# A change to a kernel

A Trainium2 kernel in raw Bass. Each change is traced through the code before it is run; then its result is given, and at the end why.

## The inputs

From the reference program:

~~~python
kernel_name = 'mk_xattn_ffn_d1_seqx_r2_3bbf11'
~~~

The reference program's inputs, by name, type and shape:

~~~text
x: float32 [8, 512, 512]
ctx_1024: float32 [8, 512, 512]
mask_BxS2_bf1: bool [8, 512]
L0_xattn_Wq: float32 [512, 512]
L0_xattn_bq: float32 [512]
L0_xattn_Wk: float32 [512, 512]
L0_xattn_bk: float32 [512]
L0_xattn_Wv: float32 [512, 512]
L0_xattn_bv: float32 [512]
L0_xattn_Wo: float32 [512, 512]
L0_xattn_bo: float32 [512]
L0_ffn_Ws: float32 [512, 8]
L0_ffn_bs: float32 [8]
L0_ffn_W1: float32 [8, 512, 2048]
L0_ffn_b1: float32 [8, 2048]
L0_ffn_W2: float32 [8, 2048, 512]
L0_ffn_b2: float32 [8, 512]
~~~

## The kernel

This version passes the check below. Parts that the changes do not touch are left out, as marked.

~~~python
import itertools
from contextlib import ExitStack
import concourse.bass as bass
from concourse import mybir
F32 = mybir.dt.float32
F32R = mybir.dt.float32r
BF16 = mybir.dt.bfloat16
F16 = mybir.dt.float16
I32 = mybir.dt.int32
U8 = mybir.dt.uint8
ALU = mybir.AluOpType
ACT = mybir.ActivationFunctionType
AX = mybir.AxisListType
P = 128
QUAD = 32
BANK = 512
MASKED = 2.0 ** 100
B, S, D = 8, 512, 512
H, DH = 16, 32
E, F = 8, 2048
N = B * S
K = N // E
DC = D // P
TB = S // P
KT = S // P
NT = N // P
HG = P // DH
GB = H // HG
NG = B * GB
NGEN = 8
NX = 4
NST = 3
NP_ = 10
PAIR = 2
NPAIR = KT // PAIR
NSTAT = 4
NSCORE = NG * KT * HG
AHEAD = 6
ROW_MASK, ROWS_MAX, ROWS_ALL = 3 * DH, 3 * DH + 1, 3 * DH + 3
SCALE = float(DH) ** -0.5
EPS = 1e-5
def raw(ap):
    return ap.bitcast(F32)
class Waiter:
    def __init__(self, engine):
        self.engine = engine
        self.passed = {}
    def wait_ge(self, sem, value):
        if self.passed.get(id(sem), 0) < value:
            self.engine.wait_ge(sem, value)
            self.passed[id(sem)] = value
class Part:
    def __init__(self, engine, step, at, cost, after, line, takes, frees):
        self.engine, self.step, self.at = engine, step, at
        self.busy, self.seen, self.moving = cost if len(cost) == 3 else (*cost, 0.0)
        self.after, self.line = after, line
        self.takes, self.frees = takes, frees
        self.ready = None
class Plan:
    def __init__(self, agenda):
        self.agenda = agenda
        self.parts = {}
        self.lines = {}
    def add(self, engine, step, at, after=(), line=None, takes=None, frees=None, cost=None):
        line = (engine, line or step[0])
        part = Part(engine, step, at + LAG.get(line, 0), cost or COST[engine][step[0]], after, line, takes, frees)
        self.parts[(engine,) + step] = part
        self.lines.setdefault(line, []).append(part)
    def run(self):
# ... lines 70 to 79 left out
        def startable(part):
# ... lines 81 to 88 left out
            if part.takes:
# ... lines 90 to 93 left out
                if kind in HELD:
                    n = taken[kind] - HELD[kind]
                    if n >= len(returned[kind]):
                        return None
                    if n >= 0:
# ... lines 99 to 104 left out
        moved = 0.0
        left = len(self.parts)
        while left:
            best = None
            for engine in a.order:
                able = []
                for line in lines_of[engine]:
                    if head[line] < len(self.lines[line]):
                        part = self.lines[line][head[line]]
                        start = startable(part)
# ... lines 115 to 161 left out
    def add(self, *step):
        self.steps.append(step)
# ... lines 164 to 176 left out
    def give_bank(self, key, i):
        self.bank[key] = (i, self.bank_uses[i], self.bank_fills[i])
        self.bank_uses[i] += 1
        if key[0] != "att":
            self.bank_fills[i] += 1
    def take_bank(self, key):
        i = next(k for k in self.bank_order if k not in self.bank_open)
        self.bank_order.remove(i)
        self.bank_order.append(i)
        if i in self.bank_late:
            self.flush()
        self.give_bank(key, i)
        return i
    def put_late(self, key, step):
        self.bank_late[self.bank[key][0]] = step
        self.later.append(step)
    def take_slot(self, key):
        i = self.slot_turn % NX
        self.slot_turn += 1
        self.slot[key] = i
        self.slot_before[key] = self.slot_holder[i]
        self.slot_holder[i] = key
        self.slot_loads[i] += 1
        self.load_no[key] = self.slot_loads[i]
        if key[0] == "residual":
            self.residuals[i] += 1
            self.residual_no[key[1:]] = self.residuals[i]
    def take_ln(self, key):
        self.ln_turn[key] = self.ln_turns
        self.ln_turns += 1
    def load(self, kind, b, t):
        self.add("first", kind, t)
        self.slot["load", kind, b, t] = t
    def stats(self, b, t):
        self.take_ln(("x", b, t))
        self.add("stats", b, t)
    def project(self, w, g, i):
        key = ("proj", w, g)
        if i == 0:
            self.bank_open.add(self.take_bank(key))
        self.add("proj", w, g, i)
        if i == DC - 1:
            bank = self.bank[key][0]
            self.bank_open.discard(bank)
            self.bank_order.remove(bank)
            self.bank_order.append(bank)
            self.put_late(key, ("proj_lo", w, g))
    def with_bank(self, *step):
        self.take_bank(step)
        self.add(*step)
    def max_of(self, g, h, t):
        key = ("max", g, h, t)
        self.with_bank(*key)
        self.put_late(key, ("sum", g, h, t))
    def max_rows(self, g):
        self.with_bank("rows", g)
        self.put_late(("rows", g), ("rows_lo", g))
# ... lines 234 to 313 left out
ENGINES = ("pe", "act", "dve", "pool", "sync")
COST = {
# ... lines 316 to 333 left out
UNDER_WAY, POOL_WAKE = 0.63, 0.52
STATISTICS = (1.020, 1.10)
LOOK = 0.03531
HELD = {"max": 3, "score": 2}
LAG = {
# ... lines 339 to 346 left out
K_AT = ((-0.90864, 0.55258), (0.61054, 0.66684), (0.32282, 0.60109), (-0.16392, -0.06662))
Q_AT = ((0.57995, 0.61005), (0.66339, 1.0318), (0.59153, 0.6359), (-0.0893, 0.59079))
MAX_AT = ((-0.55297, 0.64095), (0.29419, 0.38826), (-0.12355, 0.53628), (-0.0328, 0.05514))
ROWS_AT, RECIP_AT, RDEN_AT, OSPLIT_AT, ATT_AT = -10.45384, 13.14954, 1.23202, -19.1984, 0.75786
SPAN = {
# ... lines 352 to 356 left out
def spread(span, k, n):
    return span[0] + (span[1] - span[0]) * (k + 0.5) / n
# ... lines 359 to 362 left out
    def tile_at(kind, b, t):
        group, *span = SPAN[kind]
        return GB * b + group + spread(span, t, TB)
# ... lines 366 to 372 left out
    def slot_done(key):
        was, *at = a.slot_before[key]
        if was == "wo":
            return [("act", "wsplit", "o", at[0]), ("dve", "wsplit", "o", at[0])]
        if was == "load" and at[0] == "c":
            return [("act", "csplit", *at[1:]), ("dve", "csplit_lo", *at[1:])]
        if was == "load":
            return [("pe", "turn", *at[1:])]
        if was == "residual":
            return [("pe", "route", *at), ("sync", "x1_norm", *at)]
        return []
# ... lines 384 to 390 left out
    def ln_done(key):
        n = lns.index(key) - NSTAT
        if n < 0:
            return []
        was, *at = lns[n]
        return [("dve", "norm" if was == "x" else "x1_norm", *at)]
# ... lines 397 to 402 left out
        i, before = g - 2, (g - 2) % GB
# ... lines 404 to 458 left out
            def at(kind):
                return tile_at(kind, b, t)
# ... lines 461 to 475 left out
            def at(kind):
                return tile_at(kind, b, t)
# ... lines 478 to 517 left out
def attention_moe_kernel(nc, x, ctx_T, mask, Wq, bq, Wk, bk, Wv, bv, Wo, bo,
                         Ws, bs, W1, b1_T, W2, b2, out, hn_rows, mask_rows, qk_rows):
    ROW = hn_rows.shape[1]
    assert x.shape == (B, S, D) and ctx_T.shape == (B, D, S) and W1.shape == (E, D, F)
    x_tok = x.rearrange("b s d -> (b s) d")
    out_tok = out.rearrange("b s d -> (b s) d")
    W_IN = {"q": Wq, "k": Wk, "v": Wv}
    agenda = attention_agenda()
    with ExitStack() as top:
        def sem(name):
            return top.enter_context(nc.semaphore(name))
        def sb(scope, name, shape, dt=F32):
            return scope.enter_context(nc.sbuf_tensor(name, shape, dt))
        ps_gen = [top.enter_context(nc.psum_tensor(f"ps_gen{i}", [P, BANK], F32)) for i in range(NGEN)]
# ... lines 532 to 576 left out
        FB = 2 * P
        NPIECE = F // FB
        NF = F // P
        TT = K // P
        PIECES = E * NPIECE
        NR = 3
        A_N, B_N = QUAD, K // QUAD
        TOK0 = N // 2
        FIRST, REST = (0, 1), tuple(range(2, E))
        BITS = {FIRST: 3, REST: 2}
        SHIFTS = {g: list(range(30 - BITS[g], -1, -BITS[g])) for g in (FIRST, REST)}
# ... lines 588 to 596 left out
        after = sb(p3, "after", [P, P], BF16)
        tok = sb(p3, "tok", [P, NT], F16)
        dig_a = sb(p3, "dig_a", [P, A_N], F16)
        dig_b = sb(p3, "dig_b", [P, B_N], F16)
        count_of = sb(p3, "count_of", [P, 8], I32)
        shift_of = {g: sb(p3, f"shift_of{len(g)}", [P, len(SHIFTS[g])], I32) for g in (FIRST, REST)}
        sb(p3, "pad4", [P, 96])
        offsets = {g: sb(p3, f"offsets{len(g)}", [P, len(SHIFTS[g]), 1 << BITS[g]], I32) for g in (FIRST, REST)}
        hT = [[sb(p3, f"hT_{k}{i}", [P, DC, K], F32R) for k in ("hi", "lo")] for i in range(2)]
        gel = [sb(p3, f"gel{i}", [P, K]) for i in range(2)]
# ... lines 607 to 623 left out
        low_i = sb(p3, "low_i", [P, E, NT], I32)
        high_i = sb(p3, "high_i", [P, E, NT], I32)
        low_h = sb(p3, "low_h", [P, E, NT], F16)
        high_h = sb(p3, "high_h", [P, E, NT], F16)
        hot_a = sb(p3, "hot_a", [P, NT * 2 * A_N], F16)
        hot_b = sb(p3, "hot_b", [P, NT * 2 * B_N], F16)
        gelu_seen = sb(p3, "gelu_seen", [P, 1])
        p3.close()
# ... lines 632 to 668 left out
        s_probs_store = sem("s_probs_store")
        s_tables, s_offsets, s_sel = sem("s_tables"), sem("s_offsets"), sem("s_sel")
        s_asked, s_counted = sem("s_asked"), sem("s_counted")
        s_marked, s_totalled, s_totals, s_ranked = sem("s_marked"), sem("s_totalled"), sem("s_totals"), sem("s_ranked")
        s_hot, s_listed, s_idx = sem("s_hot"), sem("s_listed"), sem("s_idx")
        s_w1_in = [sem(f"s_w1_in{i}") for i in range(NR)]
        s_w2_in = [sem(f"s_w2_in{i}") for i in range(NR)]
# ... lines 676 to 684 left out
        def ps(*key):
            return ps_gen[agenda.bank[key][0]]
        def full(*key):
            i, _, fill = agenda.bank[key]
            return s_full[i], fill + 1
        def drained(*key):
            i, use, _ = agenda.bank[key]
            return s_drained[i], use + 1
        def free(*key):
            i, use, _ = agenda.bank[key]
            return s_drained[i], use
        def full_sem(*key):
            return s_full[agenda.bank[key][0]]
        def drained_sem(*key):
            return s_drained[agenda.bank[key][0]]
        W_NO = {"k": 0, "q": 4, "v": 8, "o": 12}
        def tile_in(kind, b, t):
            slot = agenda.slot["load", kind, b, t]
            return v_sb[:, slot, :] if (kind, b) == ("c", 0) else x_in[slot][:, :]
        def tile_landed(kind, b, t):
            if b == 0:
                return s_first_in[kind][t], 16
            key = ("load", kind, b, t)
            return s_x_in[agenda.slot[key]], 16 * agenda.load_no[key]
        def residual_slot(b, t):
            return agenda.slot["residual", b, t]
        def hn_tile(b, t):
            if b == B - 1 and t < TB - 2:
                return p_ring[t][:, :]
            if (b, t) == (B - 1, TB - 2):
                return bo_b[:, :]
            if (b, t) == (B - 1, TB - 1):
                return hnT[:, :, :].rearrange("p c t -> p (c t)")
            return x_in[residual_slot(b, t)][:, :]
        def normalised(b, t):
            return drained("out", b, t) if b == B - 1 else (s_norm_x1, b * TB + t + 1)
        def stage_of(w, c):
            if w == "o":
                return x_in[agenda.slot["wo", c]]
            return p_ring[(W_NO[w] + c) % NP_]
        def staged(w, c):
            if w == "o":
                return s_x_in[agenda.slot["wo", c]], 16 * agenda.load_no["wo", c]
            n = W_NO[w] + c
            return s_w_in[n % NP_], 16 * (n // NP_ + 1)
        def stat_slot(key):
            return agenda.ln_turn[key] % NSTAT
        def mask_rows_put(g):
            return len({i // GB for i in range(g % NST, g + 1, NST)})
        def hnT_of(n):
            return hnT if n < NT - TB else v_sb[:, n - (NT - TB), :].rearrange("p (c t) -> p c t", c=DC)
        def wide_rt(t):
            return t[:, :].rearrange("p (t a) -> p t a", a=1).to_broadcast([P, TB, E])
        PICKS = 7
        PICK_ROWS = {"k": ((0, 1), (2,)), "q": ((0, 2), (1,))}
        picks = qst[2][:, :, :].rearrange("p a (h r d) -> p a h r d", r=HG, d=DH)
        def pick(w, part, h):
            return qst[2][:, 2 * "kq".index(w) + part, h * P:(h + 1) * P]
        def picked_all():
            return full("pick", "q", HG - 1)
        def stacked(g):
            return g // NST + (1 if g % NST else 0)
        def stack_of(w, g):
            return (qst if w == "q" else kst)[g % NST]
        def bias_of(w, g):
            b, c4 = divmod(g, GB)
            return bias_q[:, b, c4:c4 + 1] if w == "q" else bias_cols[:, DC + c4:DC + c4 + 1]
        def kept(w, g, part):
            return qk_rows["qk".index(w), g % 2, part]
        def kept_rows(w, g, part):
            return kept(w, g, part).rearrange("(h d) s -> d h s", d=DH)
        x1_stored = [(s_x1_store[i], 16 * agenda.residuals[i]) for i in range(NX)]
        hn_stored = [(s_hn_store[i], 16 * agenda.residuals[i]) for i in range(NX)] + [(s_probs_store, 16 * B)]
        projections_done = [full("proj", "q", NG - 1), full("proj", "k", NG - 1), full("v", B - 1, TB - 1)]
        def round_at(i):
            return i - 2 if 2 <= i < 2 + len(SHIFTS[REST]) else None
        MARK_AT = 2 + len(SHIFTS[REST])
        HOT_AT = {0: (1,), MARK_AT + 3: (2, 3), MARK_AT + 7: (4, 5), MARK_AT + 11: (6, 7)}
        def rounds_before(group):
            return 0 if group == FIRST else len(SHIFTS[FIRST])
        def pairs_of(group):
            return [(e0, e0 + 1) for e0 in group[::2]]
        def listed_before(exps):
            return {0: 0, 1: 1, 2: 2, 4: 3, 6: 4}[exps[0]]
        EARLY = 2
        def w1_landed(n):
            return s_w1_in[n % NR], 16 * (n // NR + 1)
        def w2_landed(n):
            return s_w2_in[n % NR], 16 * (n // NR + 1)
        def w1_split(n):
            return (s_split_early, 2 * n + 1) if n < EARLY else (s_split, 4 * (n - EARLY) + 2)
        def w2_split(n):
            return (s_split_early, 2 * n + 2) if n < EARLY else (s_split, 4 * (n - EARLY) + 4)
        order = [(ex, j) for ex in range(E) for j in range(NF)]
        TAIL = 4
        BODY = len(order) - TAIL
        def gel_of(m):
            return gel_tail[m - BODY - 2] if m >= BODY + 2 else gel_s[m % 2]
        def three(psum, pairs, e):
            n = len(pairs)
            for i, ((wh, wl), (mh, ml)) in enumerate(pairs):
                e.matmul(psum, lhsT=wh, rhs=mh, start=(i == 0), stop=False)
                e.matmul(psum, lhsT=wh, rhs=ml, start=False, stop=False)
                last = e.matmul(psum, lhsT=wl, rhs=mh, start=False, stop=(i == n - 1))
            return last
        def sync_program(e):
            on = Waiter(e)
            def load_piece(n):
                ex, j = divmod(n, NPIECE)
                r = n % NR
                if n >= NR:
                    on.wait_ge(*w2_split(n - NR))
                e.dma_start(w1_raw[r][:, :, :], W1[ex, :, j * FB:(j + 1) * FB].rearrange("(c p) f -> p c f", p=P)
                            ).then_inc(s_w1_in[r], 16)
                e.dma_start(w2_raw[r][:, :, :], W2[ex, j * FB:(j + 1) * FB, :].rearrange("(c p) d -> p c d", p=P)
                            ).then_inc(s_w2_in[r], 16)
            def load_b2(ex):
                k = ex % 2
                if ex >= 2:
                    on.wait_ge(s_yb, TT * (ex - 1))
                e.dma_start(b2_b[k][:, :], b2[ex:ex + 1, :].to_broadcast([P, D])).then_inc(s_b2[k], 16)
            for kind, *at in agenda.order["sync"]:
                if kind == "first":
# ... lines 808 to 810 left out
                elif kind == "small":
                    e.dma_start(ws_sb[:, :, 0:E], Ws.rearrange("(c p) n -> p c n", p=P)).then_inc(s_small_in, 16)
                    e.dma_start(bs_b[:, :], bs.rearrange("(a n) -> a n", a=1).to_broadcast([P, E])).then_inc(s_small_in, 16)
                    e.dma_start(bo_b[:, :], bo.rearrange("(a n) -> a n", a=1).to_broadcast([P, D])).then_inc(s_small_in, 16)
                elif kind == "bias_in":
                    for n, v in enumerate((bq, bk, bv)):
# ... lines 817 to 841 left out
                elif kind == "mask_row":
# ... lines 843 to 846 left out
                    if g >= NST:
                        on.wait_ge(*full("score", g - NST, KT - 1, HG - 1))
                    src = raw(mask_rows[b:b + 1, :]).rearrange("p (a n) -> p a n", a=1).to_broadcast([1, HG, S])
                    e.dma_start(raw(kst[k][ROW_MASK:ROW_MASK + 1, :, :]), src).then_inc(s_mask_row[k], 16)
                elif kind == "rows_out":
# ... lines 852 to 912 left out
        def gpsimd_program(e):
            on = Waiter(e)
            def rsqrt(key):
                turn, i = agenda.ln_turn[key], stat_slot(key)
                on.wait_ge(s_ident, 3)
                on.wait_ge(s_ln, 3 * turn + 3)
                e.tensor_tensor(rstd[i][:, :], rstd[i][:, :], half[:, :], ALU.pow).then_inc(s_rstd, 1)
# ... lines 920 to 939 left out
            for kind, *at in agenda.order["pool"]:
# ... lines 941 to 990 left out
                elif kind == "recip":
# ... lines 992 to 996 left out
                    e.tensor_copy(rden_wide[:, :, :].rearrange("p t (h d) -> p t h d", d=DH),
                                  rden[:, :].rearrange("p (h t d) -> p t h d", t=TB, d=1).to_broadcast([P, TB, HG, DH])
                                  ).then_inc(s_rden_wide, 1)
                elif kind == "add_bias":
                    b, t = at
                    xs = residual_slot(b, t)
                    on.wait_ge(s_small_in, 16 * 3)
                    on.wait_ge(s_x_in[xs], 16 * agenda.load_no["residual", b, t])
                    e.tensor_tensor(x_in[xs][:, :], x_in[xs][:, :], bo_b[:, :], ALU.add).then_inc(s_x1, 1)
                elif kind == "out":
                    rsqrt(("x1", *at))
                elif kind == "tables":
                    for s, value in projections_done:
                        on.wait_ge(s, value)
                    n = 0
                    def made(instruction):
                        nonlocal n
                        n += 1
                        instruction.then_inc(s_tables, 1)
                        on.wait_ge(s_tables, n)
                    made(e.iota(count_of[:, :], pattern=[[1, 8]], base=0, channel_multiplier=0))
                    for group in (FIRST, REST):
                        made(e.iota(shift_of[group][:, :], pattern=[[-BITS[group], len(SHIFTS[group])]], base=SHIFTS[group][0],
                                    channel_multiplier=0))
                    made(e.iota(tok[:, :], pattern=[[P, NT]], base=-TOK0, channel_multiplier=1, allow_small_or_imprecise_dtypes=True))
                    made(e.iota(dig_a[:, :], pattern=[[1, A_N]], base=0, channel_multiplier=0, allow_small_or_imprecise_dtypes=True))
                    made(e.iota(dig_b[:, :], pattern=[[1, B_N]], base=0, channel_multiplier=0, allow_small_or_imprecise_dtypes=True))
                    made(e.memset(ones_h[:, :], 1.0))
                    made(e.affine_select(out=tri[:, :], in_=ones_h[:, :], compare_op=ALU.is_ge, fill=0.0,
                                         base=0, pattern=[[1, P]], channel_multiplier=-1))
                    made(e.memset(after[:, :], 0.0))
                    for n4 in range(4):
                        c = slice(n4 * NT, (n4 + 1) * NT)
                        made(e.affine_select(out=after[c, c], in_=ones_h[c, c], compare_op=ALU.is_gt, fill=0.0,
                                             base=0, pattern=[[1, NT]], channel_multiplier=-1))
                    for n2 in range(2):
                        made(e.memset(after[2 * n2 * NT:(2 * n2 + 1) * NT, (2 * n2 + 1) * NT:(2 * n2 + 2) * NT], 1.0))
                    assert n == TABLES
            def gather(ex):
                for tt in range(TT):
                    slot = (ex % 2) * TT + tt
                    if ex >= 2:
                        on.wait_ge(s_y, TT * (ex - 2) + tt + 1)
                    on.wait_ge(s_idx, TT * (ex + 1))
                    for s, value in hn_stored:
                        on.wait_ge(s, value)
                    e.indirect_dma_start(rows[slot][:, :], None, hn_rows[:, :],
                                         bass.IndirectOffsetOnAxis(ap=idx[:, ex, tt:tt + 1], axis=0)).then_inc(s_rows[slot], 16)
            gather(0)
            gather(1)
            for s, value in x1_stored:
                on.wait_ge(s, value)
            for ex in range(E):
                for tt in range(TT):
                    if ex < E - 1:
                        on.wait_ge(s_y, TT * ex + tt + 1)
                    else:
                        on.wait_ge(s_yb, TT * ex + tt + 1)
                    for other in range(TT):
                        if ex > 0:
                            on.wait_ge(s_add[other], 16 * ex)
                    where = bass.IndirectOffsetOnAxis(ap=idx[:, ex, tt:tt + 1], axis=0)
                    if ex < E - 1:
                        e.indirect_dma_start(out_tok, where, y_out[tt][:, :], None, compute_op=ALU.add).then_inc(s_add[tt], 16)
                    else:
                        e.indirect_dma_start(out_tok, where, y_out[tt][:, :], None).then_inc(s_add[tt], 16)
                if ex + 2 < E:
                    gather(ex + 2)
                if ex == E - 2:
                    for tt in range(TT):
                        on.wait_ge(s_idx, TT * E)
                        on.wait_ge(s_y, TT * (E - 1))
                        for other in range(TT):
                            on.wait_ge(s_add[other], 16 * (E - 1))
                        e.indirect_dma_start(y_sb[tt][:, :], None, out_tok,
                                             bass.IndirectOffsetOnAxis(ap=idx[:, E - 1, tt:tt + 1], axis=0)).then_inc(s_sum_in[tt], 16)
            for tt in range(TT):
                on.wait_ge(s_add[tt], 16 * E)
        def scalar_program(e):
# ... lines 1076 to 1175 left out
            def rows_hi(ex, tt):
                r = ex * TT + tt
                on.wait_ge(s_tr, r + 1)
                if ex >= 2:
                    on.wait_ge(s_up, NF * (ex - 1))
                e.activation(hT[ex % 2][0][:, :, tt * P:(tt + 1) * P], ps_tr[r % 2 if ex == 0 else 0][:, :].rearrange("p (c t) -> p c t", c=DC),
                             ACT.Copy).then_inc(s_hT_hi, 1)
            def gelu(m):
                k = m % 2
                bias = b1_cols[:, m:m + 1]
                on.wait_ge(s_b1_in, 16)
                on.wait_ge(s_up, m + 1)
                if m >= BODY + 2:
                    on.wait_ge(s_gel_lo, m - 1)
                elif m >= 2:
                    on.wait_ge(s_down, m - 1)
                e.activation(gel[k][:, :], ps_up[k][:, :], ACT.Gelu_apprx_tanh, bias=bias).then_inc(s_gelu, 1)
                e.activation(gel_of(m)[0][:, :], ps_up[k][:, :], ACT.Gelu_apprx_tanh, bias=bias).then_inc(s_gelu, 1)
# ... lines 1194 to 1196 left out
            for i, (ex, j) in enumerate(order):
                if i + 1 < len(order):
                    gelu(i + 1)
                if i == BODY - TT - 1:
# ... lines 1201 to 1214 left out
        def vector_program(e):
            on = Waiter(e)
            def statistics(key, src):
                turn, i = agenda.ln_turn[key], stat_slot(key)
                e.bn_stats(stat[i][:, :], src).then_inc(s_ln, 1)
                on.wait_ge(s_ln, 3 * turn + 1)
                e.bn_aggr(mv[i][:, :], stat[i][:, :]).then_inc(s_ln, 1)
                on.wait_ge(s_ln, 3 * turn + 2)
                e.tensor_scalar(rstd[i][:, :], mv[i][:, 1:2], EPS, None, ALU.add).then_inc(s_ln, 1)
            def normalise(key, tile, done, dst=None):
                turn, i = agenda.ln_turn[key], stat_slot(key)
                on.wait_ge(s_rstd, turn + 1)
                e.tensor_scalar(tile if dst is None else dst, tile, mv[i][:, 0:1], rstd[i][:, 0:1], ALU.subtract, ALU.mult).then_inc(done, 1)
            for kind, *at in agenda.order["dve"]:
                if kind == "stats":
# ... lines 1230 to 1235 left out
                elif kind == "turn_lo":
# ... lines 1237 to 1241 left out
                    e.scalar_tensor_tensor(lo[:, :, cols], ps("turn", b, t)[:, :].rearrange("p (c t) -> p c t", c=DC), keep[:, b:b + 1],
                                           raw(hi[:, :, cols]), ALU.mult, ALU.subtract).then_inc(drained_sem("turn", b, t), 1)
                elif kind == "csplit_lo":
                    b, c = at
                    on.wait_ge(s_c_hi, b * DC + c + 1)
                    e.tensor_tensor(cT[1][:, c, :], tile_in("c", b, c), raw(cT[0][:, c, :]), ALU.subtract).then_inc(s_c_lo, 1)
                elif kind == "tables":
                    on.wait_ge(s_tables, TABLES)
                    for group in (FIRST, REST):
                        n, width = len(SHIFTS[group]), 1 << BITS[group]
                        e.tensor_tensor(offsets[group][:, :, :],
                                        count_of[:, 0:width].rearrange("p (k j) -> p k j", k=1).to_broadcast([P, n, width]),
                                        shift_of[group][:, :].rearrange("p (k j) -> p k j", j=1).to_broadcast([P, n, width]),
                                        ALU.logical_shift_left).then_inc(s_offsets, 1)
                elif kind == "mask":
# ... lines 1257 to 1259 left out
                    on.wait_ge(s_any, 2)
                    e.tensor_scalar(mask_any[:, 1:2], mask_any[:, 0:1], -MASKED, None, ALU.mult).then_inc(s_any, 1)
                    on.wait_ge(s_ident, 2)
                    e.tensor_scalar(mask_diag, ident[0:B, 0:B], mask_any[:, 0:1], None, ALU.mult).then_inc(s_any, 1)
                    on.wait_ge(s_any, 3)
                    e.tensor_scalar(mask_neg, mask_u8, 1.0, mask_any[:, 1:2], ALU.subtract, ALU.mult).then_inc(s_mask, 1)
                elif kind == "scale":
                    on.wait_ge(*full("scale"))
                    e.tensor_copy(keep[:, :], ps("scale")[:, 0:B]).then_inc(drained_sem("scale"), 1)
                elif kind == "bias":
                    on.wait_ge(*full("bias"))
                    e.tensor_copy(bias_cols[:, DC:3 * DC], ps("bias")[:, DC:3 * DC])
                    e.tensor_scalar(bias_cols[:, 0:DC], ps("bias")[:, 0:DC], -SCALE, None, ALU.mult).then_inc(drained_sem("bias"), 1)
                    on.wait_ge(*drained("bias"))
                    on.wait_ge(*drained("scale"))
                    e.tensor_tensor(bias_q[:, :, :], bias_cols[:, 0:DC].rearrange("p (b c) -> p b c", b=1).to_broadcast([P, B, DC]),
                                    keep[:, :].rearrange("p (b c) -> p b c", c=1).to_broadcast([P, B, DC]), ALU.mult).then_inc(s_any, 1)
                elif kind == "wsplit":
                    w, c = at
# ... lines 1279 to 1282 left out
                    e.scalar_tensor_tensor(w_lo[w][:, c, :], stage_of(w, c)[:, :], -SCALE if w == "q" else 1.0, raw(w_hi[w][:, c, :]),
                                           ALU.mult, ALU.subtract).then_inc(s_w_lo, 1)
                elif kind == "proj_lo":
                    w, g = at
# ... lines 1287 to 1307 left out
                elif kind == "rows_lo":
# ... lines 1309 to 1312 left out
                    e.scalar_tensor_tensor(max_rows[1], ps("rows", g)[0:HG * TB, 0:P], -1.0, raw(max_rows[0]),
                                           ALU.mult, ALU.subtract).then_inc(drained_sem("rows", g), 1)
                elif kind == "recip":
                    g, = at
# ... lines 1317 to 1328 left out
                elif kind == "divide":
# ... lines 1330 to 1332 left out
                    on.wait_ge(*drained("rden", g))
                    e.tensor_tensor(att_n[:, :], ps("att", g)[:, :], att_n[:, :], ALU.mult).then_inc(drained_sem("att", g), 1)
                elif kind == "v":
                    b, t = at
# ... lines 1337 to 1402 left out
                elif kind == "choice":
# ... lines 1404 to 1409 left out
                    on.wait_ge(s_lg, 9 * b + 8)
                    e.tensor_tensor(v, v, wide_rt(rt_sum), ALU.mult).then_inc(s_lg, 1)
            n_sel = 0
            def mark():
                nonlocal n_sel
                n_sel += 1
                return s_sel, 1
            def start_search():
                e.memset(thr[:, :], 0).then_inc(*mark())
            def ask(group, k):
                ne, nc_ = len(group), 1 << BITS[group]
                if k == 0:
                    e.memset(cnt[:, :], float(K)).then_inc(*mark())
                cand_v = cand[:, 0:ne * nc_].rearrange("p (e j) -> p e j", j=nc_)
                ind_v = ind[:, 0:NT * ne * (nc_ - 1)].rearrange("p (t e j) -> p t e j", e=ne, j=nc_ - 1)
                on.wait_ge(s_offsets, 2)
                on.wait_ge(s_sel, n_sel)
                e.tensor_tensor(cand_v, offsets[group][:, k:k + 1, :].to_broadcast([P, ne, nc_]),
                                thr[:, group[0]:group[0] + ne].rearrange("p (e a) -> p e a", a=1).to_broadcast([P, ne, nc_]),
                                ALU.bitwise_or).then_inc(*mark())
                on.wait_ge(s_sel, n_sel)
                e.tensor_tensor(ind_v, probs[:, :, group[0]:group[0] + ne].rearrange("p t (e a) -> p t e a", a=1)
                                .to_broadcast([P, NT, ne, nc_ - 1]),
                                cand_v.bitcast(F32)[:, :, 1:nc_].rearrange("p (a e) j -> p a e j", a=1)
                                .to_broadcast([P, NT, ne, nc_ - 1]), ALU.is_ge).then_inc(*(mark() if group == REST else (s_asked, 1)))
                if group == REST:
                    n = ne * (nc_ - 1)
                    on.wait_ge(s_sel, n_sel)
                    e.tensor_tensor(ind[:, 0:NT // 2 * n], ind[:, 0:NT // 2 * n], ind[:, NT // 2 * n:NT * n], ALU.add).then_inc(*mark())
                    on.wait_ge(s_sel, n_sel)
                    e.tensor_tensor(ind[:, 0:NT // 4 * n], ind[:, 0:NT // 4 * n], ind[:, NT // 4 * n:NT // 2 * n], ALU.add).then_inc(s_asked, 1)
            def answer(group, k):
                ne, nc_ = len(group), 1 << BITS[group]
                cand_v = cand[:, 0:ne * nc_].rearrange("p (e j) -> p e j", j=nc_)
                cnt_v = cnt[:, 0:ne * nc_].rearrange("p (e j) -> p e j", j=nc_)
                okc_v = okc[:, 0:ne * nc_].rearrange("p (e j) -> p e j", j=nc_)
                part = ps_den[:, 0:NT // 4 * ne * (nc_ - 1)].rearrange("p (t e j) -> p e j t", e=ne, j=nc_ - 1)
                on.wait_ge(s_counted, rounds_before(group) + k + 1)
                e.reduce_sum(cnt_v[:, :, 1:nc_], part, AX.X).then_inc(*mark())
                on.wait_ge(s_sel, n_sel)
                e.scalar_tensor_tensor(okc_v, cnt_v, float(K), cand_v.bitcast(F32), ALU.is_ge, ALU.mult).then_inc(*mark())
                on.wait_ge(s_sel, n_sel)
                e.reduce_max(thr[:, group[0]:group[0] + ne].bitcast(F32), okc_v, AX.X).then_inc(*mark())
            def mark_chosen(group):
                ne, e0 = len(group), group[0]
                wide_thr = thr[:, e0:e0 + ne].bitcast(F32).rearrange("p (e a) -> p e a", a=1).to_broadcast([P, ne, NT])
                mine = probs[:, :, e0:e0 + ne].rearrange("p t e -> p e t")
                on.wait_ge(s_sel, n_sel)
                e.tensor_tensor(marks[:, e0:e0 + ne, 0, :], mine, wide_thr, ALU.is_gt).then_inc(*mark())
                e.tensor_tensor(marks[:, e0:e0 + ne, 1, :], mine, wide_thr, ALU.is_equal).then_inc(s_marked, 1)
            def keep_totals(group):
                n = len(pairs_of(group)) * P
                on.wait_ge(s_totalled, 1 if group == FIRST else 2)
                e.tensor_copy(totals[:, 0:n], ps_first[:, 0:n] if group == FIRST else ps_den[:, 0:n]).then_inc(s_totals, 1)
            def slots(group):
                ne, e0 = len(group), group[0]
                c = slice(e0, e0 + ne)
                rank = ps_den[:, 0:ne * 2 * NT].rearrange("p (e m t) -> p e m t", m=2, t=NT)
                on.wait_ge(s_ranked, 1 if group == FIRST else 2)
                e.tensor_tensor(ranked[:, 0:ne, :, :], rank, marks[:, c, :, :], ALU.mult).then_inc(*mark())
                on.wait_ge(s_sel, n_sel)
                e.scalar_tensor_tensor(slot_i[:, c, :], ranked[:, 0:ne, 0, :], -1.0, ranked[:, 0:ne, 1, :], ALU.add, ALU.add).then_inc(*mark())
                on.wait_ge(s_sel, n_sel)
                e.tensor_single_scalar(low_i[:, c, :], slot_i[:, c, :], A_N - 1, ALU.bitwise_and).then_inc(*mark())
                t_low = n_sel
                e.tensor_single_scalar(high_i[:, c, :], slot_i[:, c, :], 5, ALU.arith_shift_right).then_inc(*mark())
                t_high = n_sel
                on.wait_ge(s_sel, t_low)
                e.tensor_copy(low_h[:, c, :], low_i[:, c, :]).then_inc(*mark())
                on.wait_ge(s_sel, t_high)
                e.tensor_copy(high_h[:, c, :], high_i[:, c, :]).then_inc(*mark())
            def hot_view(tile, ne, width):
                return tile[:, 0:NT * ne * width].rearrange("p (t e a) -> p t e a", e=ne, a=width)
            def hot_low(exps):
                ne, e0 = len(exps), exps[0]
                on.wait_ge(s_listed, listed_before(exps))
                on.wait_ge(s_sel, n_sel)
                e.tensor_tensor(hot_view(hot_a, ne, A_N),
                                low_h[:, e0:e0 + ne, :].rearrange("p e (t a) -> p t e a", a=1).to_broadcast([P, NT, ne, A_N]),
                                dig_a[:, :].rearrange("p (t e a) -> p t e a", t=1, e=1).to_broadcast([P, NT, ne, A_N]),
                                ALU.is_equal).then_inc(*mark())
            def hot_high(exps):
                ne, e0 = len(exps), exps[0]
                on.wait_ge(s_listed, listed_before(exps))
                e.tensor_tensor(hot_view(hot_b, ne, B_N),
                                high_h[:, e0:e0 + ne, :].rearrange("p e (t a) -> p t e a", a=1).to_broadcast([P, NT, ne, B_N]),
                                dig_b[:, :].rearrange("p (t e a) -> p t e a", t=1, e=1).to_broadcast([P, NT, ne, B_N]),
                                ALU.is_equal).then_inc(*mark())
                on.wait_ge(s_sel, n_sel)
                e.tensor_tensor(hot_view(hot_b, ne, B_N), hot_view(hot_b, ne, B_N),
                                tok[:, :].rearrange("p (t e a) -> p t e a", e=1, a=1).to_broadcast([P, NT, ne, B_N]),
                                ALU.mult).then_inc(s_hot, 1)
            def write_idx(exps):
                on.wait_ge(s_listed, listed_before(exps) + 1)
                for n, ex in enumerate(exps):
                    for r in range(P // QUAD):
                        src = ps_den[n * A_N:(n + 1) * A_N, n * B_N + r:(n + 1) * B_N:P // QUAD]
                        e.tensor_scalar(idx[r * QUAD:(r + 1) * QUAD, ex, :], src, float(TOK0), None, ALU.add).then_inc(s_idx, 1)
            def route_beside(i):
                if round_at(i - 1) is not None:
                    answer(REST, round_at(i - 1))
                if round_at(i) is not None:
                    ask(REST, round_at(i))
                if i == MARK_AT:
                    mark_chosen(REST)
                if i == MARK_AT + 1:
                    keep_totals(REST)
                if i == MARK_AT + 2:
                    slots(REST)
                if i in HOT_AT:
                    hot_low(HOT_AT[i])
                    if i == 0:
                        hot_high(HOT_AT[i])
                if i > 0 and i - 1 in HOT_AT and i > 1:
                    hot_high(HOT_AT[i - 1])
                if i == 1:
                    write_idx(HOT_AT[0])
                if i > 2 and i - 2 in HOT_AT:
                    write_idx(HOT_AT[i - 2])
            start_search()
            for k in range(len(SHIFTS[FIRST])):
                ask(FIRST, k)
                answer(FIRST, k)
            mark_chosen(FIRST)
            keep_totals(FIRST)
            slots(FIRST)
            hot_low((0,))
            hot_high((0,))
            write_idx((0,))
            def rows_lo(ex, tt):
                r = ex * TT + tt
                cols = slice(tt * P, (tt + 1) * P)
                on.wait_ge(s_hT_hi, r + 1)
                if ex >= 2:
                    on.wait_ge(s_up, NF * (ex - 1))
                hi, lo = hT[ex % 2]
                e.tensor_tensor(lo[:, :, cols], ps_tr[r % 2 if ex == 0 else 0][:, :].rearrange("p (c t) -> p c t", c=DC),
                                raw(hi[:, :, cols]), ALU.subtract).then_inc(s_hT_lo, 1)
            def gelu_lo(m):
                k = m % 2
                on.wait_ge(s_gelu, 2 * m + 2)
                hi, lo = gel_of(m)
                e.tensor_tensor(lo[:, :], gel[k][:, :], raw(hi[:, :]), ALU.subtract).then_inc(s_gel_lo, 1)
            def split_piece(n):
                r = n % NR
                on.wait_ge(*w1_landed(n))
                if n >= NR:
                    on.wait_ge(s_up, 2 * (n - NR) + 2)
                e.tensor_copy(w1s[r][0][:, :, :], w1_raw[r][:, :, :]).then_inc(s_split, 1)
                on.wait_ge(s_split, 4 * (n - EARLY) + 1)
                e.tensor_tensor(w1s[r][1][:, :, :], w1_raw[r][:, :, :], raw(w1s[r][0][:, :, :]), ALU.subtract).then_inc(s_split, 1)
                on.wait_ge(*w2_landed(n))
                if n >= NR:
                    on.wait_ge(s_down, 2 * (n - NR) + 2)
                e.tensor_copy(w2s[r][0][:, :, :], w2_raw[r][:, :, :]).then_inc(s_split, 1)
                on.wait_ge(s_split, 4 * (n - EARLY) + 3)
                e.tensor_tensor(w2s[r][1][:, :, :], w2_raw[r][:, :, :], raw(w2s[r][0][:, :, :]), ALU.subtract).then_inc(s_split, 1)
            def early_w1_lo(n):
                on.wait_ge(s_split_act, 2 * n + 1)
                e.tensor_tensor(w1s[n][1][:, :, :], w1_raw[n][:, :, :], raw(w1s[n][0][:, :, :]), ALU.subtract).then_inc(s_split_early, 1)
            def early_w2_lo(n):
                on.wait_ge(s_split_act, 2 * n + 2)
                e.tensor_tensor(w2s[n][1][:, :, :], w2_raw[n][:, :, :], raw(w2s[n][0][:, :, :]), ALU.subtract).then_inc(s_split_early, 1)
            rows_lo(0, 0)
            rows_lo(0, 1)
# ... lines 1575 to 1581 left out
            for i, (ex, j) in enumerate(order):
                if i + 1 < len(order):
                    gelu_lo(i + 1)
                if i == len(order) - 1:
                    for tt in range(TT):
                        slot = (ex % 2) * TT + tt
# ... lines 1588 to 1590 left out
                        e.scalar_tensor_tensor(y_out[tt][:, :], ps_y[tt], rows[slot][:, D + ex:D + ex + 1], b2_scaled[tt][:, :],
                                               ALU.mult, ALU.add).then_inc(s_yb, 1)
                elif j == NF - 1:
                    on.wait_ge(s_b2[ex % 2], 16 * (ex // 2 + 1))
# ... lines 1595 to 1612 left out
        def tensor_program(e):
# ... lines 1614 to 1749 left out
                    on.wait_ge(*drained("route", b, t))
                    on.wait_ge(s_small_in, 16 * 3)
                    on.wait_ge(s_ws0, 1)
                    for c in range(DC):
                        last = e.matmul(ps("logits", b, t)[c * QUAD:(c + 1) * QUAD, 0:P], lhsT=ws_sb[:, c, :], rhs=own[:, c, :],
                                        start=True, stop=True)
                    last.then_inc(full_sem("logits", b, t), 1)
                elif kind == "back":
                    b, t = at
                    on.wait_ge(*free("back", b, t))
                    on.wait_ge(*drained("logits", b, t))
                    e.transpose(ps("back", b, t)[:, 0:P], hnT_of(b * TB + t)[:, 0, :], ident[:, :]).then_inc(full_sem("back", b, t), 1)
            def count(group, k):
                ne, nc_ = len(group), 1 << BITS[group]
                part = NT // 4 * ne * (nc_ - 1)
                for i in range(NGEN):
                    on.wait_ge(s_drained[i], agenda.bank_uses[i])
                on.wait_ge(s_tables, TABLES)
                on.wait_ge(s_asked, rounds_before(group) + k + 1)
                parts = 1 if group == REST else 4
                for n in range(parts):
                    last = e.matmul(ps_den[:, 0:part], lhsT=ones_h[:, :], rhs=ind[:, n * part:(n + 1) * part], start=(n == 0), stop=(n == parts - 1))
                last.then_inc(s_counted, 1)
            def keep_busy(n, psum=ps_gen[2]):
                on.wait_ge(s_drained[2], agenda.bank_uses[2])
                on.wait_ge(s_split_act, 1)
                for _ in range(n):
                    e.matmul(psum[:, :], lhsT=w1s[0][0][:, 0, 0:P], rhs=w1s[0][0][:, 0:2, :], start=True, stop=True)
            def pair_marks(e0):
                return marks[:, e0:e0 + 2, :, :].rearrange("p e m t -> p (e m t)")
            def total(group):
                psum = ps_first if group == FIRST else ps_den
                on.wait_ge(s_marked, 1 if group == FIRST else 2)
                for n, (e0, _) in enumerate(pairs_of(group)):
                    last = e.matmul(psum[:, n * P:(n + 1) * P], lhsT=pair_marks(e0), rhs=ones_h[:, :], start=True, stop=True)
                last.then_inc(s_totalled, 1)
            def rank_all(group):
                on.wait_ge(s_totals, 1 if group == FIRST else 2)
                for n, (e0, _) in enumerate(pairs_of(group)):
                    c = slice(n * P, (n + 1) * P)
                    e.matmul(ps_den[:, c], lhsT=tri[:, :], rhs=pair_marks(e0), start=True, stop=False)
                    last = e.matmul(ps_den[:, c], lhsT=totals[:, c], rhs=after[:, :], start=False, stop=True)
                last.then_inc(s_ranked, 1)
            def list_slots(exps):
                ne = len(exps)
                a = hot_a[:, 0:NT * ne * A_N].rearrange("p (t m) -> p t m", t=NT)
                b = hot_b[:, 0:NT * ne * B_N].rearrange("p (t m) -> p t m", t=NT)
                on.wait_ge(s_hot, listed_before(exps) + 1)
                if exps == (1,):
                    on.wait_ge(s_hT_lo, TT)
                for t in range(NT):
                    last = e.matmul(ps_den[0:ne * A_N, 0:ne * B_N], lhsT=a[:, t, :], rhs=b[:, t, :], start=(t == 0), stop=(t == NT - 1))
                last.then_inc(s_listed, 1)
            def route_beside(i):
                if round_at(i - 1) is not None:
                    count(REST, round_at(i - 1))
                if i == MARK_AT + 1:
                    total(REST)
                if i == MARK_AT + 2:
                    rank_all(REST)
                if i == 1:
                    list_slots(HOT_AT[0])
                if i > 2 and i - 2 in HOT_AT:
                    list_slots(HOT_AT[i - 2])
            for k in range(len(SHIFTS[FIRST])):
                count(FIRST, k)
                if k > 1:
                    keep_busy(4)
            total(FIRST)
            rank_all(FIRST)
            keep_busy(12)
            list_slots((0,))
            keep_busy(12)
            def turn_rows(ex, tt):
                r = ex * TT + tt
                slot = (ex % 2) * TT + tt
                on.wait_ge(s_idx, TT)
                if ex > 0:
                    on.wait_ge(s_hT_lo, r)
                elif r >= 2:
                    on.wait_ge(s_hT_lo, r - 1)
                on.wait_ge(s_rows[slot], 16 * (ex // 2 + 1))
                for c in range(DC):
                    last = e.transpose(ps_tr[r % 2 if ex == 0 else 0][:, c * P:(c + 1) * P], rows[slot][:, c * P:(c + 1) * P], ident[:, :])
                last.then_inc(s_tr, 1)
            def up(m):
                ex, j = divmod(m, NF)
                n = m // 2
                w = w1s[n % NR]
                col = slice((j % 2) * P, (j % 2 + 1) * P)
                hh = hT[ex % 2]
                if m >= 2:
                    on.wait_ge(s_gelu, 2 * (m - 1))
                on.wait_ge(*w1_split(n))
                on.wait_ge(s_hT_lo, TT * (ex + 1))
                three(ps_up[m % 2][:, :], [((w[0][:, c, col], w[1][:, c, col]), (hh[0][:, c, :], hh[1][:, c, :]))
                                           for c in range(DC)], e).then_inc(s_up, 1)
# ... lines 1847 to 1859 left out
            def down(m):
                ex, j = divmod(m, NF)
                for tt in range(TT):
                    last = down_tile(m, tt)
                    if j == NF - 1 and tt < TT - 1:
                        last.then_inc(s_y_full, 1)
                last.then_inc(s_down, 1)
            def up_half(m, n2, high):
                w = w1s[0]
                col = slice(m * P, (m + 1) * P)
                toks = slice(n2 * (K // 2), (n2 + 1) * (K // 2))
                psum = ps_up[m][:, toks]
                if high:
                    on.wait_ge(s_hT_hi, 2 * n2 + 2)
                    on.wait_ge(s_split_act, 1)
# ... lines 1875 to 1898 left out
            for i, (ex, j) in enumerate(order[:BODY]):
# ... lines 1900 to 1903 left out
                if ex + 1 < E and NF - 6 <= j < NF - 2:
                    turn_rows(ex + 1, j - (NF - 6))
            for m in range(BODY + 1, len(order)):
                up(m)
            for tt in range(TT):
                for m in range(BODY, len(order)):
                    last = down_tile(m, tt)
                last.then_inc(s_tail, 1)
        TABLES = 15
        with nc.Block() as block:
            @block.sync
            def _(e):
                sync_program(e)
            @block.gpsimd
            def _(e):
                gpsimd_program(e)
            @block.scalar
            def _(e):
                scalar_program(e)
            @block.vector
            def _(e):
                vector_program(e)
            @block.tensor
            def _(e):
                tensor_program(e)
_INS = ['x', 'ctx_1024', 'mask_BxS2_bf1', 'L0_xattn_Wq', 'L0_xattn_bq', 'L0_xattn_Wk', 'L0_xattn_bk', 'L0_xattn_Wv',
        'L0_xattn_bv', 'L0_xattn_Wo', 'L0_xattn_bo', 'L0_ffn_Ws', 'L0_ffn_bs', 'L0_ffn_W1', 'L0_ffn_b1', 'L0_ffn_W2',
        'L0_ffn_b2']
def kernel(**inputs):
# ... lines 1933 to 1937 left out
    for name in _INS:
# ... lines 1939 to 1944 left out
        args.append(nc.dram_tensor(f"in_{name}", a.shape, mybir.dt.from_np(a.dtype), kind="ExternalInput").ap())
    b, s, d = inputs['x'].shape
    e = inputs['L0_ffn_Ws'].shape[1]
    out = nc.dram_tensor("out_x", (b, s, d), F32, kind="ExternalOutput").ap()
    hn_rows = nc.dram_tensor("hn_rows", (b * s, d + e), F32, kind="Internal").ap()
    mask_rows = nc.dram_tensor("mask_rows", inputs['mask_BxS2_bf1'].shape, F32R, kind="Internal").ap()
    qk_rows = nc.dram_tensor("qk_rows", (2, 2, 2, 128, s), F32, kind="Internal").ap()
# ... lines 1952 to 1955 left out
~~~

## The check

Each version is built for the chip and then run in the instruction-level simulator with its race detector on. The run must end, and the outputs must be finite and agree with the reference within bounds. A version can fail by a data race, a semaphore race, a deadlock, NaN or inf, wrong values, a read of memory that it has not written, or a refusal by the build. The simulator fills memory that was never written with NaN and refuses most reads of bytes that still belong to an earlier tile.

## Change 1, to the kernel above

~~~diff
--- before.py
+++ after.py
@@ -767,6 +767,7 @@
         def listed_before(exps):
             return {0: 0, 1: 1, 2: 2, 4: 3, 6: 4}[exps[0]]
         EARLY = 2
+        HIGH_AT = 2 + 4 * len(SHIFTS[FIRST]) + 8
         def w1_landed(n):
             return s_w1_in[n % NR], 16 * (n // NR + 1)
         def w2_landed(n):
@@ -1032,6 +1033,13 @@
                     for n2 in range(2):
                         made(e.memset(after[2 * n2 * NT:(2 * n2 + 1) * NT, (2 * n2 + 1) * NT:(2 * n2 + 2) * NT], 1.0))
                     assert n == TABLES
+            def number_first():
+                high = hot_b[:, 0:NT * B_N].rearrange("p (t a) -> p t a", a=B_N)
+                on.wait_ge(s_sel, HIGH_AT)
+                on.wait_ge(s_tables, TABLES)
+                e.tensor_tensor(high, high, tok[:, :].rearrange("p (t a) -> p t a", a=1).to_broadcast([P, NT, B_N]), ALU.mult
+                                ).then_inc(s_hot, 1)
+            number_first()
             def gather(ex):
                 for tt in range(TT):
                     slot = (ex % 2) * TT + tt
@@ -1474,10 +1482,10 @@
                 t_low = n_sel
                 e.tensor_single_scalar(high_i[:, c, :], slot_i[:, c, :], 5, ALU.arith_shift_right).then_inc(*mark())
                 t_high = n_sel
+                on.wait_ge(s_sel, t_high)
+                e.tensor_copy(high_h[:, c, :], high_i[:, c, :]).then_inc(*mark())
                 on.wait_ge(s_sel, t_low)
                 e.tensor_copy(low_h[:, c, :], low_i[:, c, :]).then_inc(*mark())
-                on.wait_ge(s_sel, t_high)
-                e.tensor_copy(high_h[:, c, :], high_i[:, c, :]).then_inc(*mark())
             def hot_view(tile, ne, width):
                 return tile[:, 0:NT * ne * width].rearrange("p (t e a) -> p t e a", e=ne, a=width)
             def hot_low(exps):
@@ -1487,14 +1495,18 @@
                 e.tensor_tensor(hot_view(hot_a, ne, A_N),
                                 low_h[:, e0:e0 + ne, :].rearrange("p e (t a) -> p t e a", a=1).to_broadcast([P, NT, ne, A_N]),
                                 dig_a[:, :].rearrange("p (t e a) -> p t e a", t=1, e=1).to_broadcast([P, NT, ne, A_N]),
-                                ALU.is_equal).then_inc(*mark())
+                                ALU.is_equal).then_inc(*(mark() if exps != (0,) else (s_hot, 1)))
             def hot_high(exps):
                 ne, e0 = len(exps), exps[0]
                 on.wait_ge(s_listed, listed_before(exps))
+                on.wait_ge(s_sel, n_sel)
                 e.tensor_tensor(hot_view(hot_b, ne, B_N),
                                 high_h[:, e0:e0 + ne, :].rearrange("p e (t a) -> p t e a", a=1).to_broadcast([P, NT, ne, B_N]),
                                 dig_b[:, :].rearrange("p (t e a) -> p t e a", t=1, e=1).to_broadcast([P, NT, ne, B_N]),
                                 ALU.is_equal).then_inc(*mark())
+                if exps == (0,):
+                    assert n_sel == HIGH_AT, n_sel
+                    return
                 on.wait_ge(s_sel, n_sel)
                 e.tensor_tensor(hot_view(hot_b, ne, B_N), hot_view(hot_b, ne, B_N),
                                 tok[:, :].rearrange("p (t e a) -> p t e a", e=1, a=1).to_broadcast([P, NT, ne, B_N]),
@@ -1533,8 +1545,8 @@
             mark_chosen(FIRST)
             keep_totals(FIRST)
             slots(FIRST)
+            hot_high((0,))
             hot_low((0,))
-            hot_high((0,))
             write_idx((0,))
             def rows_lo(ex, tt):
                 r = ex * TT + tt
@@ -1794,7 +1806,7 @@
                 ne = len(exps)
                 a = hot_a[:, 0:NT * ne * A_N].rearrange("p (t m) -> p t m", t=NT)
                 b = hot_b[:, 0:NT * ne * B_N].rearrange("p (t m) -> p t m", t=NT)
-                on.wait_ge(s_hot, listed_before(exps) + 1)
+                on.wait_ge(s_hot, listed_before(exps) + 2)
                 if exps == (1,):
                     on.wait_ge(s_hT_lo, TT)
                 for t in range(NT):
~~~

### Trace

1. Hunks in order.
 - `HIGH_AT = 2 + 4 * len(SHIFTS[FIRST]) + 8`: a constant for `s_sel`.
 - `number_first` on the pool queue, called before `gather(0)`: reads `hot_b` and `tok`, writes `hot_b` in place, waits on `s_sel` and `s_tables`, adds 1 to `s_hot`.
 - `slots`: the `high_h` copy now precedes the `low_h` copy.
 - `hot_low`: for `(0,)` it increments `s_hot` in place of `s_sel`.
 - `hot_high`: a new wait on `s_sel`; for `(0,)` it asserts the count and returns before the multiply.
 - Vector: `hot_high((0,))` before `hot_low((0,))`.
 - `list_slots`: waits for `listed_before(exps) + 2`.

2. Does the assertion `n_sel == HIGH_AT` hold at build time? `BITS[FIRST]` is 3, so `SHIFTS[FIRST]` is 27, 24, ..., 0: ten entries, and `HIGH_AT` = 2 + 40 + 8 = 50. `start_search` marks 1. `ask(FIRST, 0)` marks the `cnt` memset (2) and `cand` (3); its `ind` write increments `s_asked`, not `s_sel`. `answer` marks three, giving 6. Each later round adds 1 + 3, so after ten rounds the count is 42. `mark_chosen` marks once (43), its second write going to `s_marked`. `keep_totals` marks none. `slots` marks `ranked` 44, `slot_i` 45, `low_i` 46, `high_i` 47, `high_h` 48, `low_h` 49. `hot_high((0,))` marks 50. The assertion holds.

3. Is the reorder in `slots` still guarded? `t_low` is 46 and `t_high` 47. The `high_h` copy waits for 47. The later wait for 46 emits nothing, because `Waiter` has already passed 47; that also covers `low_i`, since `s_sel` is raised only by Vector among the printed lines and its queue is strict FIFO. `hot_high((0,))` then waits for `n_sel` = 49, so `high_h` has been written. That wait is the added one; without it the read of `high_h` would rest on queue order alone, which the Trainium skill's VectorE page says does not make a read after write safe. `hot_low((0,))` waits for 50, which includes `low_h` at 49.

4. Does Pool see finished data? It waits on `s_sel` 50, and the increment to 50 sits on the `is_equal` write of `hot_b`. That instruction was itself issued after 49 had arrived, so 50 cannot be reached by another increment. `tok` was written by Pool's own iota under `made`, whose last wait reached 15: 1 + 2 + 3 iotas, `ones_h`, `tri`, the `after` memset, 4 selects, 2 memsets = 15 = `TABLES`. The `s_tables` wait in `number_first` is therefore already satisfied, and the Q7 core ordering concern is closed for `tok` by it.

5. Do the views agree? `B_N` = 512 // 32 = 16 and `NT` = 32, so `high` covers 512 fp16 elements as `[128, 32, 16]`. `hot_view(hot_b, 1, 16)` covers the same 512 in order t, e, a with e of size 1. `tok` viewed `[128, 32, 1]` broadcasts along a. The value at (p, t) is p + 128t - 2048, between -2048 and 2047, exact in fp16, and the multiplicand is 0 or 1. The product equals the removed Vector one.

6. Is the operation legal for Pool? All three operands are in SBUF, none in PSUM, and the skill's GPSIMD page describes `TENSOR_TENSOR` with per-element fp32 computing there. The code already issues `tensor_tensor` with `ALU.add` and `ALU.pow` on this queue. The Trainium skill does not list fp16 multiply by name; output and inputs share one dtype, and the in-place pattern is identical on both sides. A small residue of doubt stays with the builder.

7. `s_hot` now has two sources for the first list. Could the wait for 2 be met by something else? Vector's `hot_low((0,))` and Pool's multiply each add 1, in either order. The third increment is the multiply in `hot_high((1,))`, behind `on.wait_ge(s_listed, 1)`. `s_listed` reaches 1 only when `list_slots((0,))` finishes, and that follows its wait for 2. So 2 means exactly those two.
 Later: `(1,)` waits for 3, and the third increment brings 3. `(2, 3)` waits for 4, its increment lying behind `s_listed` 2. `(4, 5)` waits for 5 and `(6, 7)` for 6, behind 3 and 4. Each increment follows the previous wait.

8. For the later lists, does `s_hot` still imply `hot_a`? There `hot_low` marks `s_sel`, and `hot_high` waits for `n_sel` before its multiply increments `s_hot`. For `(0,)` the removed mark is replaced by `hot_low`'s own `s_hot` increment. Both operands of the matmul are covered.

9. Overwriting: `hot_high((1,))` writes the same 512 elements that Pool writes. It waits on `s_listed` 1, which follows the PE's wait for both increments, so Pool's write and PE's read are over. `hot_low((0,))` runs beside Pool but writes `hot_a` and reads `low_h` and `dig_a`; `hot_a` and `hot_b` are separate allocations of the same scope. The `p3` scope reuses addresses of other phases, and the layout is partly left out; yet Vector's `is_equal` writes `hot_b` before Pool does, with the wait between, and swapping low and high drops no cross-engine wait, since `listed_before((0,))` is 0.

10. Could Pool's new blocking wait stall the machine? Pool reaches it after its whole agenda. The next Pool work, `gather(0)`, needs `s_idx` >= 4, produced by `write_idx((0,))` after `list_slots((0,))`, which lies after this multiply anyway. The chain search → 50 → Pool → `s_hot` 2 → `s_listed` 1 → `s_idx` 4 → gather contains no back edge. The search needs `s_drained`, `s_tables`, `s_asked`, `s_counted` among others, none raised by Pool after the agenda in printed lines. PE's `keep_busy(12)` between waits on `s_drained[2]` and `s_split_act`, unaffected.

11. Other readers of `s_sel` or `s_hot` by fixed value? None among the printed lines; `scalar_program` and Vector lines 1575 to 1581 are left out in part and are not guessed at. `s_sel` 51 is first raised after `s_listed` 1 in the printed code, so Pool's wait for 50 precedes it.

12. Weighing: no printed line yields a fault. The riskiest new access is Pool's in-place write of `hot_b` between Vector's write and PE's read; `on.wait_ge(s_sel, HIGH_AT)` closes the front and `on.wait_ge(s_hot, listed_before(exps) + 2)` the back. The version is expected to pass, the remaining risk being a builder rule on the Pool multiply or an unseen wait.

Verdict before the run: it passes the check (chance of passing: 89 in 100).

### Result

The version passed the check. It also gave the right result on a Trainium2 chip.

## Why change 1 passed

A near version failed with a data race:

~~~text
RaceCondition: Single-core race (core 0)
READ(hot_a) without proper synchronization with prior op WRITE(hot_a) which is DVE instruction #1370, but this READ is only synchronized with DVE instructions through #1369.
Prior Instruction I-8675 : DVE TensorTensor wait:S[s_sel]>=50 out=[dt.float16@hot_a_set:[[2048, 128], [1, 1024]]] in=[dt.float16@low_h_set:[[256, 128], [1, 32], [0, 32]], dt.float16@dig_a_set:[[32, 128], [0, 32], [1, 32]]] op=AluOpType.is_equal  update:S[s_totals]++1
[cut]
~~~

From that version to this one:

~~~diff
--- before.py
+++ after.py
@@ -1496,5 +1496,5 @@
                                 low_h[:, e0:e0 + ne, :].rearrange("p e (t a) -> p t e a", a=1).to_broadcast([P, NT, ne, A_N]),
                                 dig_a[:, :].rearrange("p (t e a) -> p t e a", t=1, e=1).to_broadcast([P, NT, ne, A_N]),
-                                ALU.is_equal).then_inc(*(mark() if exps != (0,) else (s_totals, 1)))
+                                ALU.is_equal).then_inc(*(mark() if exps != (0,) else (s_hot, 1)))
             def hot_high(exps):
                 ne, e0 = len(exps), exps[0]
@@ -1797,5 +1797,5 @@
                 last.then_inc(s_totalled, 1)
             def rank_all(group):
-                on.wait_ge(s_totals, 1 if group == FIRST else 3)
+                on.wait_ge(s_totals, 1 if group == FIRST else 2)
                 for n, (e0, _) in enumerate(pairs_of(group)):
                     c = slice(n * P, (n + 1) * P)
@@ -1807,7 +1807,5 @@
                 a = hot_a[:, 0:NT * ne * A_N].rearrange("p (t m) -> p t m", t=NT)
                 b = hot_b[:, 0:NT * ne * B_N].rearrange("p (t m) -> p t m", t=NT)
-                on.wait_ge(s_hot, listed_before(exps) + 1)
-                if exps == (0,):
-                    on.wait_ge(s_totals, 1)
+                on.wait_ge(s_hot, listed_before(exps) + 2)
                 if exps == (1,):
                     on.wait_ge(s_hT_lo, TT)
~~~

The weakest place is the first list's `hot_a`. Its writer, `hot_low((0,))`, no longer marks `s_sel`, and Vector now issues it after the `is_equal` that brings `s_sel` to 50. Pool's multiply, which waits for 50, therefore says nothing about it. The PE is protected because this write adds 1 to `s_hot`, Pool's multiply adds 1, and `on.wait_ge(s_hot, listed_before(exps) + 2)` asks for 2. No third increment can come earlier: the next is behind `s_listed` 1.

The near version put the increment on `s_totals` and had `list_slots` wait for `s_totals` 1. `keep_totals(FIRST)` had already raised that counter to 1, and `rank_all(FIRST)` had already waited for it, so `hot_low((0,))` was only the second increment and the wait did not cover it. The message agrees: the unordered write is DVE #1370 with `update:S[s_totals]++1`, and the PE is covered only through #1369. That is likely the `is_equal` on `hot_b`, reached through Pool's `s_hot`; the message does not name it. The reader is likely `list_slots((0,))`.

The rule comes from the code's semaphore counts: a wait orders a write only if its value cannot be reached without that write's increment or a later one of the same engine. The near version on the chip: not run.

The trace in hindsight. The forecast was right. Step 7 decided it, counting both sources of `s_hot` and placing the third increment behind `s_listed` 1; step 8 tied this to `hot_a`. Recounted: 2 + 4 × 10 + 8 = 50, which the near version's printed `s_sel` wait of 50 matches; 15 `made` calls; four `s_idx` increments per expert. The open doubt of steps 6 and 12, whether Pool's fp16 multiply is accepted, is settled by the pass, and for the chip by the separate correct run there. Steps 9 and 11 left unseen layout and waits open; the simulator's pass shows no fault from them in the run.

To carry over. When a producer's increment is moved to another semaphore, count every earlier increment of that semaphore, and check that the consumer's wait value cannot be reached without the moved one.
